# A change to a kernel

A Trainium2 kernel in Tile. Each change is traced through the code before it is run; then its result is given, and at the end why.

## The inputs

From the reference program:

~~~python
kernel_name = 'mk_seq_postln_d1_jaxref_r8_f17f9a'
_drawn_inputs = setup_inputs
def setup_inputs(seed: int=0):
    np.random.seed(seed)
    _w = jnp.asarray
    def _L0_attn_setup():
        import jax, jax.numpy as jnp
        import numpy as np
        H, KV, HD, HID = (32, 8, 128, 512)
        THETA, FACTOR, HI_FF, LO_FF, ORIG_MAX = (500000.0, 8.0, 4.0, 1.0, 1024)
        def _llama3_inv_freq():
            inv = 1.0 / THETA ** (np.arange(0, HD, 2, dtype=np.float64) / HD)
            wavelen = 2.0 * np.pi / inv
            low_wl = ORIG_MAX / LO_FF
            high_wl = ORIG_MAX / HI_FF
            smooth = (ORIG_MAX / wavelen - LO_FF) / (HI_FF - LO_FF)
            scaled = np.where(wavelen > low_wl, inv / FACTOR, inv)
            mid = (wavelen <= low_wl) & (wavelen >= high_wl)
            scaled = np.where(mid, (1 - smooth) * inv / FACTOR + smooth * inv, scaled)
            return scaled.astype(np.float32)
        def _rope_cos_sin(T):
            inv = _llama3_inv_freq()
            pos = np.arange(T, dtype=np.float32)
            freqs = pos[:, None] * inv[None, :]
            emb = np.concatenate([freqs, freqs], axis=-1)
            return (jnp.asarray(np.cos(emb)), jnp.asarray(np.sin(emb)))
        def _rotate_half(x):
            x1, x2 = jnp.split(x, 2, axis=-1)
            return jnp.concatenate([-x2, x1], axis=-1)
        key = jax.random.key(seed)
        ks = jax.random.split(key, 5)
        s = 1.0 / np.sqrt(HID)
        return {'x': jax.random.normal(ks[0], (1, 256, HID), jnp.float32), 'wq': jax.random.normal(ks[1], (HID, H * HD), jnp.float32) * s, 'wk': jax.random.normal(ks[2], (HID, KV * HD), jnp.float32) * s, 'wv': jax.random.normal(ks[3], (HID, KV * HD), jnp.float32) * s, 'wo': jax.random.normal(ks[4], (H * HD, HID), jnp.float32) * s}
    _L0_attn_in = _L0_attn_setup()
    def _L0_ffn_setup():
        import jax, jax.numpy as jnp
        import numpy as np
        RMS_EPS = 1e-05
        key = jax.random.key(seed)
        k1, k2, k3, k4 = jax.random.split(key, 4)
        B, S, H, I = (1, 256, 512, 1792)
        x = jax.random.normal(k1, (B, S, H), dtype=jnp.float32)
        ln_w = jnp.ones((H,), dtype=jnp.float32)
        gate_w = jax.random.normal(k2, (I, H), dtype=jnp.float32) * 0.02
        up_w = jax.random.normal(k3, (I, H), dtype=jnp.float32) * 0.02
        down_w = jax.random.normal(k4, (H, I), dtype=jnp.float32) * 0.02
        return {'x': x, 'ln_w': ln_w, 'gate_w': gate_w, 'up_w': up_w, 'down_w': down_w}
    _L0_ffn_in = _L0_ffn_setup()
    _d = {'L0_attn_x': _L0_attn_in['x'], 'L0_attn_wq': _L0_attn_in['wq'], 'L0_attn_wk': _L0_attn_in['wk'], 'L0_attn_wv': _L0_attn_in['wv'], 'L0_attn_wo': _L0_attn_in['wo'], 'L0_ffn_ln_w': _L0_ffn_in['ln_w'], 'L0_ffn_gate_w': _L0_ffn_in['gate_w'], 'L0_ffn_up_w': _L0_ffn_in['up_w'], 'L0_ffn_down_w': _L0_ffn_in['down_w']}
    _x0 = _d['L0_attn_x']
    _d['L0_attn_x'] = jax.random.normal(jax.random.fold_in(jax.random.key(seed), 1), (1, 1024, 512), dtype=_x0.dtype)
    del _x0
    return _d
def setup_inputs(seed=0):
    import zlib
    import numpy as np
    out = dict(_drawn_inputs(seed))
    spreads = {'L0_ffn_ln_w': (1.0, 0.2)}
    factors = {}
    for name, (base, spread) in spreads.items():
        noise = np.random.default_rng([zlib.crc32(name.encode()), seed]).standard_normal(out[name].shape)
        drawn = base * np.exp(spread * noise) if base else spread * noise
        out[name] = jnp.asarray(drawn.astype(out[name].dtype))
    for name, factor in factors.items():
        out[name] = (out[name] * factor).astype(out[name].dtype)
    return out
~~~

## The kernel

This version passes the check below.

~~~python
import math
from contextlib import ExitStack
import concourse.bass as bass
import concourse.tile as tile
from concourse import mybir
from concourse._compat import with_exitstack
from concourse.masks import make_causal_mask, make_identity
F32 = mybir.dt.float32
AF = mybir.ActivationFunctionType
ALU = mybir.AluOpType
AX = mybir.AxisListType
PSUM = bass.MemoryType.PSUM
P = 128
T = 1024
HID = 512
HEADS = 32
KV = 8
HD = 128
REP = HEADS // KV
INNER = 1792
NT = T // P
NC = HID // P
NI = INNER // P
W = 512
EPS = 1e-5
MASKED = -3.0e38
@with_exitstack
def kernel_body(
    ctx: ExitStack,
    tc: tile.TileContext,
    x: bass.AP,
    wq: bass.AP,
    wk: bass.AP,
    wv: bass.AP,
    wo: bass.AP,
    ln_w: bass.AP,
    gate_t: bass.AP,
    up_t: bass.AP,
    down_t: bass.AP,
    rope_cos: bass.AP,
    rope_sin: bass.AP,
    out: bass.AP,
):
    nc = tc.nc
    scale = 1.0 / math.sqrt(HD)
    const = ctx.enter_context(tc.tile_pool(name="const", bufs=1))
    keep = ctx.enter_context(tc.tile_pool(name="keep", bufs=1))
    wp = ctx.enter_context(tc.tile_pool(name="wp", bufs=5))
    small = ctx.enter_context(tc.tile_pool(name="small", bufs=8))
    ps_s = ctx.enter_context(tc.tile_pool(name="ps_s", bufs=2, space=PSUM))
    ps_t = ctx.enter_context(tc.tile_pool(name="ps_t", bufs=2, space=PSUM))
    ps_m = ctx.enter_context(tc.tile_pool(name="ps_m", bufs=2, space=PSUM))
    def pair(name):
        return ps_s.tile([P, 2 * W], F32, tag="pair", name=name)
    def tbank(name):
        return ps_t.tile([P, 4, P], F32, tag="tbank", name=name)
    def mbank(name):
        return ps_m.tile([P, W], F32, tag="mbank", name=name)
    def stat(tag, name):
        return small.tile([P, 1], F32, tag=tag, name=name)
    def weight(name, src):
        rows, cols = src.shape
        t = wp.tile([P, 4, W], F32, tag="w", name=name)
        nc.sync.dma_start(
            t[:, : rows // P, :cols], src.rearrange("(c p) f -> p c f", p=P)
        )
        return t
    res = [keep.tile([P, HID], F32, tag=f"res{i}", name=f"res{i}") for i in range(NT)]
    for i in range(NT):
        nc.sync.dma_start(res[i], x[i * P : (i + 1) * P, :])
    ident = const.tile([P, P], F32, tag="ident", name="ident")
    make_identity(nc, ident)
    mask = const.tile([P, P], F32, tag="mask", name="mask")
    make_causal_mask(nc, mask, mask_val=MASKED)
    eps = const.tile([P, 1], F32, tag="eps", name="eps")
    nc.gpsimd.memset(eps, EPS)
    lnw = const.tile([P, NC], F32, tag="lnw", name="lnw")
    with ExitStack() as att:
        ap = att.enter_context(tc.tile_pool(name="ap", bufs=1))
        kp = att.enter_context(tc.tile_pool(name="kp", bufs=2))
        qp = att.enter_context(tc.tile_pool(name="qp", bufs=REP + 1))
        pp = att.enter_context(tc.tile_pool(name="pp", bufs=2 * REP))
        tp = att.enter_context(tc.tile_pool(name="tp", bufs=3))
        op = att.enter_context(tc.tile_pool(name="op", bufs=2))
        cos = ap.tile([P, T], F32, tag="cos", name="cos")
        sin = ap.tile([P, T], F32, tag="sin", name="sin")
        xT = ap.tile([P, NC, T], F32, tag="xT", name="xT")
        v = ap.tile([P, NT, KV * HD], F32, tag="v", name="v")
        def group_weights(g):
            wk_g = kp.tile([P, NC, HD], F32, tag="wk", name=f"wk{g}")
            nc.sync.dma_start(
                wk_g,
                wk[:, g * HD : (g + 1) * HD].rearrange("(c p) f -> p c f", p=P),
            )
            cols = slice(g * REP * HD, (g + 1) * REP * HD)
            return wk_g, weight(f"wq{g}", wq[:, cols]), weight(f"wo{g}", wo[cols, :])
        wv_h = [weight("wv0", wv[:, :W])]
        loaded = group_weights(0)
        nc.sync.dma_start(cos, rope_cos)
        nc.sync.dma_start(sin, rope_sin)
        wv_h.append(weight("wv1", wv[:, W:]))
        nc.sync.dma_start(lnw, ln_w.rearrange("(c p) -> p c", p=P))
        for i in range(NT):
            pt = tbank(f"xt_ps{i}")
            for c in range(NC):
                nc.tensor.transpose(pt[:, c, :], res[i][:, c * P : (c + 1) * P], ident)
            nc.vector.tensor_copy(xT[:, :, i * P : (i + 1) * P], pt)
        for h in range(2):
            for j in range(NT):
                pv = mbank(f"v_ps{h}_{j}")
                for c in range(NC):
                    nc.tensor.matmul(
                        pv,
                        lhsT=xT[:, c, j * P : (j + 1) * P],
                        rhs=wv_h[h][:, c, :],
                        start=(c == 0),
                        stop=(c == NC - 1),
                    )
                nc.scalar.copy(v[:, j, h * W : (h + 1) * W], pv)
        def project(dst, w, cols, name):
            for h in range(T // W):
                ts = slice(h * W, (h + 1) * W)
                ps = mbank(f"{name}_ps{h}")
                for c in range(NC):
                    nc.tensor.matmul(
                        ps,
                        lhsT=w[:, c, cols],
                        rhs=xT[:, c, ts],
                        start=(c == 0),
                        stop=(c == NC - 1),
                    )
                a = op.tile([P, W], F32, tag="rope_a", name=f"{name}_a{h}")
                b = op.tile([P, W], F32, tag="rope_b", name=f"{name}_b{h}")
                nc.vector.tensor_tensor(a, ps, cos[:, ts], ALU.mult)
                nc.vector.tensor_tensor(b[:64, :], ps[64:, :], sin[64:, ts], ALU.mult)
                nc.vector.tensor_tensor(b[64:, :], ps[:64, :], sin[:64, ts], ALU.mult)
                nc.gpsimd.tensor_tensor(dst[:, ts], a, b, ALU.add)
        def scores(g, i, h, qT, kT):
            n = (i + 1) * P
            u = f"{g}_{i}_{h}"
            s = pair(f"s{u}")
            for k0 in range(0, n, W):
                k1 = min(n, k0 + W)
                nc.tensor.matmul(
                    s[:, k0:k1],
                    lhsT=qT[:, i * P : (i + 1) * P],
                    rhs=kT[:, k0:k1],
                    start=True,
                    stop=True,
                )
            nc.vector.tensor_tensor(s[:, i * P : n], s[:, i * P : n], mask, ALU.add)
            nmax = stat("nmax", f"nmax{u}")
            nc.vector.tensor_reduce(nmax, s[:, :n], AX.X, ALU.max, negate=True)
            p = pp.tile([P, T], F32, tag="p", name=f"p{u}")
            total = stat("total", f"total{u}")
            nc.scalar.activation(p[:, :n], s[:, :n], AF.Exp, bias=nmax, accum_out=total)
            share = stat("share", f"share{u}")
            nc.vector.reciprocal(share, total)
            nc.gpsimd.tensor_scalar(
                p[:, :n], p[:, :n], share, 1.0, ALU.mult, ALU.mult
            )
            return p
        def values_steps(g, i, probs):
            u = f"{g}_{i}"
            pTs = {}
            o = mbank(f"o{u}")
            oT = op.tile([P, REP, P], F32, tag="oT", name=f"oT{u}")
            def turn(j):
                pt = tbank(f"pt{u}_{j}")
                for h in range(REP):
                    nc.tensor.transpose(
                        pt[:, h, :], probs[h][:, j * P : (j + 1) * P], ident
                    )
                pTs[j] = tp.tile([P, REP, P], F32, tag="pT", name=f"pT{u}_{j}")
                nc.scalar.copy(pTs[j], pt)
            def weigh(j):
                nc.tensor.matmul(
                    o,
                    lhsT=v[:, j, g * HD : (g + 1) * HD],
                    rhs=pTs.pop(j).rearrange("p h q -> p (h q)"),
                    start=(j == 0),
                    stop=(j == i),
                )
                if j == i:
                    nc.vector.tensor_copy(oT.rearrange("p h q -> p (h q)"), o)
            steps = [lambda: turn(0)]
            for j in range(1, i + 1):
                steps.append(lambda j=j: turn(j))
                steps.append(lambda j=j: weigh(j - 1))
            steps.append(lambda: weigh(i))
            return steps, oT
        def project_out(g, i, oT, wo_g):
            y = mbank(f"y{g}_{i}")
            for h in range(REP):
                nc.tensor.matmul(
                    y,
                    lhsT=oT[:, h, :],
                    rhs=wo_g[:, h, :],
                    start=(h == 0),
                    stop=(h == REP - 1),
                )
            nc.vector.tensor_tensor(res[i], y, res[i], ALU.add)
        steps, after, ready = [], None, None
        for g in range(KV):
            wk_g, wq_g, wo_g = loaded
            nc.gpsimd.tensor_scalar(wk_g, wk_g, scale, 1.0, ALU.mult, ALU.mult)
            kT = kp.tile([P, T], F32, tag="kT", name=f"kT{g}")
            project(kT, wk_g, slice(0, HD), f"k{g}")
            qTs = []
            for h in range(REP):
                qTs.append(qp.tile([P, T], F32, tag="qT", name=f"qT{g}_{h}"))
                project(qTs[h], wq_g, slice(h * HD, (h + 1) * HD), f"q{g}_{h}")
            if g + 1 < KV:
                loaded = group_weights(g + 1)
            for i in range(NT):
                probs = []
                for h in range(REP):
                    probs.append(scores(g, i, h, qTs[h], kT))
                    if h == 0 and ready is not None:
                        project_out(*ready)
                        ready = None
                    for step in steps[
                        h * len(steps) // REP : (h + 1) * len(steps) // REP
                    ]:
                        step()
                ready = after
                steps, oT = values_steps(g, i, probs)
                after = (g, i, oT, wo_g)
        if ready is not None:
            project_out(*ready)
        for step in steps:
            step()
        project_out(*after)
    with ExitStack() as ffn:
        fp = ffn.enter_context(tc.tile_pool(name="fp", bufs=1))
        gp = ffn.enter_context(tc.tile_pool(name="gp", bufs=3))
        nT = fp.tile([P, NC, T], F32, tag="nT", name="nT")
        hT = fp.tile([P, NI, T], F32, tag="hT", name="hT")
        def statistics(i, name):
            parts = small.tile([P, 6], F32, tag="bn", name=f"{name}_bn{i}")
            nc.vector.bn_stats(parts, res[i])
            mv = small.tile([P, 2], F32, tag="mv", name=f"{name}_mv{i}")
            nc.vector.bn_aggr(mv, parts)
            return mv
        def rstd(var, factor, name):
            r = stat("rstd", name)
            nc.scalar.activation(r, var, AF.Sqrt, bias=eps, scale=factor)
            nc.vector.reciprocal(r, r)
            return r
        for i in range(NT):
            mv = statistics(i, "ln1")
            r = rstd(mv[:, 1:2], 1.0, f"ln1_r{i}")
            nc.vector.tensor_scalar(
                res[i], res[i], mv[:, 0:1], r, ALU.subtract, ALU.mult
            )
            sq = gp.tile([P, HID], F32, tag="sq", name=f"sq{i}")
            total = stat("total", f"sqsum{i}")
            nc.scalar.activation(sq, res[i], AF.Square, accum_out=total)
            r = rstd(total, 1.0 / HID, f"rms_r{i}")
            n = gp.tile([P, HID], F32, tag="n", name=f"n{i}")
            nc.vector.tensor_scalar(n, res[i], r, None, ALU.mult)
            pt = tbank(f"nt_ps{i}")
            for c in range(NC):
                nc.tensor.transpose(pt[:, c, :], n[:, c * P : (c + 1) * P], ident)
            for c in range(NC):
                nc.vector.tensor_scalar(
                    nT[:, c, i * P : (i + 1) * P],
                    pt[:, c, :],
                    lnw[:, c : c + 1],
                    None,
                    ALU.mult,
                )
        for i0 in range(0, INNER, W):
            i1 = min(INNER, i0 + W)
            wg = weight(f"wg{i0}", gate_t[:, i0:i1])
            wu = weight(f"wu{i0}", up_t[:, i0:i1])
            for m in range(i0 // P, i1 // P):
                cols = slice(m * P - i0, (m + 1) * P - i0)
                for h in range(T // W):
                    ts = slice(h * W, (h + 1) * W)
                    gu = pair(f"gu{m}_{h}")
                    for k, w in enumerate((wg, wu)):
                        for c in range(NC):
                            nc.tensor.matmul(
                                gu[:, k * W : (k + 1) * W],
                                lhsT=w[:, c, cols],
                                rhs=nT[:, c, ts],
                                start=(c == 0),
                                stop=(c == NC - 1),
                            )
                    s = gp.tile([P, W], F32, tag="silu", name=f"silu{m}_{h}")
                    nc.scalar.activation(s, gu[:, :W], AF.Silu)
                    nc.vector.tensor_tensor(hT[:, m, ts], gu[:, W:], s, ALU.mult)
        wd = [
            weight(f"wd{i0}", down_t[i0 : min(INNER, i0 + W), :])
            for i0 in range(0, INNER, W)
        ]
        for i in range(NT):
            y = mbank(f"f{i}")
            for m in range(NI):
                nc.tensor.matmul(
                    y,
                    lhsT=hT[:, m, i * P : (i + 1) * P],
                    rhs=wd[m // 4][:, m % 4, :],
                    start=(m == 0),
                    stop=(m == NI - 1),
                )
            nc.vector.tensor_tensor(res[i], y, res[i], ALU.add)
            mv = statistics(i, "ln2")
            r = rstd(mv[:, 1:2], 1.0, f"ln2_r{i}")
            o = gp.tile([P, HID], F32, tag="o", name=f"o{i}")
            nc.vector.tensor_scalar(o, res[i], mv[:, 0:1], r, ALU.subtract, ALU.mult)
            nc.sync.dma_start(out[i * P : (i + 1) * P, :], o)
def _rope_tables():
    import numpy as np
    theta, factor, hi_ff, lo_ff, orig_max = 500000.0, 8.0, 4.0, 1.0, 1024
    inv = 1.0 / theta ** (np.arange(0, HD, 2, dtype=np.float64) / HD)
    wavelen = 2.0 * np.pi / inv
    low_wl = orig_max / lo_ff
    high_wl = orig_max / hi_ff
    smooth = (orig_max / wavelen - lo_ff) / (hi_ff - lo_ff)
    scaled = np.where(wavelen > low_wl, inv / factor, inv)
    mid = (wavelen <= low_wl) & (wavelen >= high_wl)
    scaled = np.where(mid, (1 - smooth) * inv / factor + smooth * inv, scaled)
    freqs = np.arange(T, dtype=np.float32)[:, None] * scaled.astype(np.float32)[None, :]
    cos, sin = np.cos(freqs).T, np.sin(freqs).T
    return (
        np.ascontiguousarray(np.concatenate([cos, cos])),
        np.ascontiguousarray(np.concatenate([sin, -sin])),
    )
def kernel(**inputs):
    import numpy as np
    from concourse import bacc
    from concourse.bass_utils import run_bass_kernel_spmd
    given = {k: np.asarray(a) for k, a in inputs.items()}
    cos, sin = _rope_tables()
    arrays = {
        "x": given["L0_attn_x"].reshape(T, HID),
        "wq": given["L0_attn_wq"],
        "wk": given["L0_attn_wk"],
        "wv": given["L0_attn_wv"],
        "wo": given["L0_attn_wo"],
        "ln_w": given["L0_ffn_ln_w"],
        "gate_t": given["L0_ffn_gate_w"].T,
        "up_t": given["L0_ffn_up_w"].T,
        "down_t": given["L0_ffn_down_w"].T,
        "rope_cos": cos,
        "rope_sin": sin,
    }
    arrays = {k: np.ascontiguousarray(a) for k, a in arrays.items()}
    nc = bacc.Bacc("TRN2", target_bir_lowering=False, num_devices=1)
    args = [
        nc.dram_tensor(k, a.shape, mybir.dt.from_np(a.dtype), kind="ExternalInput").ap()
        for k, a in arrays.items()
    ]
    out = nc.dram_tensor("out", (T, HID), F32, kind="ExternalOutput").ap()
    with tile.TileContext(nc) as tc:
        kernel_body(tc, *args, out)
    r = run_bass_kernel_spmd(nc, [arrays], core_ids=[0])
    return r.results[0]["out"].reshape(1, T, HID)
~~~

## The check

Each version is built for the chip and then run in the instruction-level simulator with its race detector on. The run must end, and the outputs must be finite and agree with the reference within bounds. A version can fail by a data race, a semaphore race, a deadlock, NaN or inf, wrong values, a read of memory that it has not written, or a refusal by the build. The simulator fills memory that was never written with NaN and refuses most reads of bytes that still belong to an earlier tile. Tile gives a tile its slot at its first write; tiles of one tag take their slots in the order in which the code first writes them, while other ready work may be reordered; a deadlock over slots is found when the kernel is built.

## Change 1, to the kernel above

~~~diff
--- before.py
+++ after.py
@@ -4,7 +4,7 @@
 import concourse.tile as tile
 from concourse import mybir
 from concourse._compat import with_exitstack
-from concourse.masks import make_causal_mask, make_identity
+from concourse.masks import make_identity
 F32 = mybir.dt.float32
 AF = mybir.ActivationFunctionType
 ALU = mybir.AluOpType
@@ -22,6 +22,8 @@
 NC = HID // P
 NI = INNER // P
 W = 512
+Q = 32
+B = P // Q
 EPS = 1e-5
 MASKED = -3.0e38
 @with_exitstack
@@ -45,15 +47,12 @@
     scale = 1.0 / math.sqrt(HD)
     const = ctx.enter_context(tc.tile_pool(name="const", bufs=1))
     keep = ctx.enter_context(tc.tile_pool(name="keep", bufs=1))
-    wp = ctx.enter_context(tc.tile_pool(name="wp", bufs=5))
+    wp = ctx.enter_context(tc.tile_pool(name="wp", bufs=4))
     small = ctx.enter_context(tc.tile_pool(name="small", bufs=8))
     ps_s = ctx.enter_context(tc.tile_pool(name="ps_s", bufs=2, space=PSUM))
-    ps_t = ctx.enter_context(tc.tile_pool(name="ps_t", bufs=2, space=PSUM))
-    ps_m = ctx.enter_context(tc.tile_pool(name="ps_m", bufs=2, space=PSUM))
+    ps_m = ctx.enter_context(tc.tile_pool(name="ps_m", bufs=4, space=PSUM))
     def pair(name):
         return ps_s.tile([P, 2 * W], F32, tag="pair", name=name)
-    def tbank(name):
-        return ps_t.tile([P, 4, P], F32, tag="tbank", name=name)
     def mbank(name):
         return ps_m.tile([P, W], F32, tag="mbank", name=name)
     def stat(tag, name):
@@ -70,53 +69,62 @@
         nc.sync.dma_start(res[i], x[i * P : (i + 1) * P, :])
     ident = const.tile([P, P], F32, tag="ident", name="ident")
     make_identity(nc, ident)
-    mask = const.tile([P, P], F32, tag="mask", name="mask")
-    make_causal_mask(nc, mask, mask_val=MASKED)
+    mask = const.tile([P, Q], F32, tag="mask", name="mask")
+    nc.gpsimd.memset(mask, 0.0)
+    for h in range(REP):
+        nc.gpsimd.affine_select(
+            mask[h * Q : (h + 1) * Q, :],
+            mask[h * Q : (h + 1) * Q, :],
+            pattern=[[-1, Q]],
+            base=0,
+            channel_multiplier=1,
+            compare_op=ALU.is_ge,
+            fill=MASKED,
+        )
     eps = const.tile([P, 1], F32, tag="eps", name="eps")
     nc.gpsimd.memset(eps, EPS)
     lnw = const.tile([P, NC], F32, tag="lnw", name="lnw")
     with ExitStack() as att:
         ap = att.enter_context(tc.tile_pool(name="ap", bufs=1))
-        kp = att.enter_context(tc.tile_pool(name="kp", bufs=2))
-        qp = att.enter_context(tc.tile_pool(name="qp", bufs=REP + 1))
-        pp = att.enter_context(tc.tile_pool(name="pp", bufs=2 * REP))
-        tp = att.enter_context(tc.tile_pool(name="tp", bufs=3))
+        pp = att.enter_context(tc.tile_pool(name="pp", bufs=3))
+        xp = att.enter_context(tc.tile_pool(name="xp", bufs=2))
+        yp = att.enter_context(tc.tile_pool(name="yp", bufs=2))
         op = att.enter_context(tc.tile_pool(name="op", bufs=2))
         cos = ap.tile([P, T], F32, tag="cos", name="cos")
         sin = ap.tile([P, T], F32, tag="sin", name="sin")
         xT = ap.tile([P, NC, T], F32, tag="xT", name="xT")
-        v = ap.tile([P, NT, KV * HD], F32, tag="v", name="v")
         def group_weights(g):
-            wk_g = kp.tile([P, NC, HD], F32, tag="wk", name=f"wk{g}")
+            wk_g = ap.tile([P, NC, HD], F32, tag="wk", name=f"wk{g}")
             nc.sync.dma_start(
                 wk_g,
                 wk[:, g * HD : (g + 1) * HD].rearrange("(c p) f -> p c f", p=P),
             )
             cols = slice(g * REP * HD, (g + 1) * REP * HD)
             return wk_g, weight(f"wq{g}", wq[:, cols]), weight(f"wo{g}", wo[cols, :])
-        wv_h = [weight("wv0", wv[:, :W])]
+        wv_h = weight("wv0", wv[:, :W])
         loaded = group_weights(0)
         nc.sync.dma_start(cos, rope_cos)
         nc.sync.dma_start(sin, rope_sin)
-        wv_h.append(weight("wv1", wv[:, W:]))
         nc.sync.dma_start(lnw, ln_w.rearrange("(c p) -> p c", p=P))
         for i in range(NT):
-            pt = tbank(f"xt_ps{i}")
+            pt = mbank(f"xt_ps{i}").rearrange("p (c t) -> p c t", c=NC)
             for c in range(NC):
                 nc.tensor.transpose(pt[:, c, :], res[i][:, c * P : (c + 1) * P], ident)
             nc.vector.tensor_copy(xT[:, :, i * P : (i + 1) * P], pt)
-        for h in range(2):
+        def values(h, w):
+            v = ap.tile([P, NT, W], F32, tag="v", name=f"v{h}")
             for j in range(NT):
                 pv = mbank(f"v_ps{h}_{j}")
                 for c in range(NC):
                     nc.tensor.matmul(
                         pv,
                         lhsT=xT[:, c, j * P : (j + 1) * P],
-                        rhs=wv_h[h][:, c, :],
+                        rhs=w[:, c, :],
                         start=(c == 0),
                         stop=(c == NC - 1),
                     )
-                nc.scalar.copy(v[:, j, h * W : (h + 1) * W], pv)
+                nc.scalar.copy(v[:, j, :], pv)
+            return v
         def project(dst, w, cols, name):
             for h in range(T // W):
                 ts = slice(h * W, (h + 1) * W)
@@ -134,21 +142,32 @@
                 nc.vector.tensor_tensor(a, ps, cos[:, ts], ALU.mult)
                 nc.vector.tensor_tensor(b[:64, :], ps[64:, :], sin[64:, ts], ALU.mult)
                 nc.vector.tensor_tensor(b[64:, :], ps[:64, :], sin[:64, ts], ALU.mult)
-                nc.gpsimd.tensor_tensor(dst[:, ts], a, b, ALU.add)
-        def scores(g, i, h, qT, kT):
-            n = (i + 1) * P
-            u = f"{g}_{i}_{h}"
+                nc.gpsimd.tensor_tensor(dst(h, a), dst(h, a, a), dst(h, a, b), ALU.add)
+        def keys_at(kT):
+            def at(h, _, src=None):
+                return kT[:, h * W : (h + 1) * W] if src is None else src
+            return at
+        def queries_at(qT, head):
+            def at(h, _, src=None):
+                if src is None:
+                    n = W // Q
+                    return qT[:, h * n : (h + 1) * n, head, :]
+                return src.rearrange("p (n q) -> p n q", q=Q)
+            return at
+        def scores(g, t, qT, kT, x):
+            n = (t + 1) * Q
+            u = f"{g}_{t}"
             s = pair(f"s{u}")
             for k0 in range(0, n, W):
                 k1 = min(n, k0 + W)
                 nc.tensor.matmul(
                     s[:, k0:k1],
-                    lhsT=qT[:, i * P : (i + 1) * P],
+                    lhsT=qT[:, t, :, :].rearrange("p h q -> p (h q)"),
                     rhs=kT[:, k0:k1],
                     start=True,
                     stop=True,
                 )
-            nc.vector.tensor_tensor(s[:, i * P : n], s[:, i * P : n], mask, ALU.add)
+            nc.vector.tensor_tensor(s[:, t * Q : n], s[:, t * Q : n], mask, ALU.add)
             nmax = stat("nmax", f"nmax{u}")
             nc.vector.tensor_reduce(nmax, s[:, :n], AX.X, ALU.max, negate=True)
             p = pp.tile([P, T], F32, tag="p", name=f"p{u}")
@@ -159,36 +178,37 @@
             nc.gpsimd.tensor_scalar(
                 p[:, :n], p[:, :n], share, 1.0, ALU.mult, ALU.mult
             )
-            return p
-        def values_steps(g, i, probs):
+            nc.vector.transpose(
+                x[:, : t + 1, t % B, :],
+                p[:, :n].rearrange("p (b k) -> p b k", k=Q),
+            )
+        def gather(g, i, x):
+            y = yp.tile([P, NT, REP, P], F32, tag="y", name=f"y{g}_{i}")
+            for h in range(REP):
+                for b in range(B):
+                    nc.sync.dma_start(
+                        y[b * Q : (b + 1) * Q, : i + 1, h, :],
+                        x[h * Q : (h + 1) * Q, b : B * (i + 1) : B, :, :].rearrange(
+                            "p j t q -> p j (t q)"
+                        ),
+                    )
+            return y
+        def values_steps(g, i, y, v):
             u = f"{g}_{i}"
-            pTs = {}
             o = mbank(f"o{u}")
             oT = op.tile([P, REP, P], F32, tag="oT", name=f"oT{u}")
-            def turn(j):
-                pt = tbank(f"pt{u}_{j}")
-                for h in range(REP):
-                    nc.tensor.transpose(
-                        pt[:, h, :], probs[h][:, j * P : (j + 1) * P], ident
-                    )
-                pTs[j] = tp.tile([P, REP, P], F32, tag="pT", name=f"pT{u}_{j}")
-                nc.scalar.copy(pTs[j], pt)
+            col = (g % 4) * HD
             def weigh(j):
                 nc.tensor.matmul(
                     o,
-                    lhsT=v[:, j, g * HD : (g + 1) * HD],
-                    rhs=pTs.pop(j).rearrange("p h q -> p (h q)"),
+                    lhsT=v[:, j, col : col + HD],
+                    rhs=y[:, j, :, :].rearrange("p h q -> p (h q)"),
                     start=(j == 0),
                     stop=(j == i),
                 )
                 if j == i:
-                    nc.vector.tensor_copy(oT.rearrange("p h q -> p (h q)"), o)
-            steps = [lambda: turn(0)]
-            for j in range(1, i + 1):
-                steps.append(lambda j=j: turn(j))
-                steps.append(lambda j=j: weigh(j - 1))
-            steps.append(lambda: weigh(i))
-            return steps, oT
+                    nc.scalar.copy(oT.rearrange("p h q -> p (h q)"), o)
+            return [lambda j=j: weigh(j) for j in range(i + 1)], oT
         def project_out(g, i, oT, wo_g):
             y = mbank(f"y{g}_{i}")
             for h in range(REP):
@@ -200,31 +220,39 @@
                     stop=(h == REP - 1),
                 )
             nc.vector.tensor_tensor(res[i], y, res[i], ALU.add)
+        v = values(0, wv_h)
         steps, after, ready = [], None, None
         for g in range(KV):
             wk_g, wq_g, wo_g = loaded
             nc.gpsimd.tensor_scalar(wk_g, wk_g, scale, 1.0, ALU.mult, ALU.mult)
-            kT = kp.tile([P, T], F32, tag="kT", name=f"kT{g}")
-            project(kT, wk_g, slice(0, HD), f"k{g}")
-            qTs = []
+            kT = ap.tile([P, T], F32, tag="kT", name=f"kT{g}")
+            project(keys_at(kT), wk_g, slice(0, HD), f"k{g}")
+            qT = ap.tile([P, T // Q, REP, Q], F32, tag="qT", name=f"qT{g}")
             for h in range(REP):
-                qTs.append(qp.tile([P, T], F32, tag="qT", name=f"qT{g}_{h}"))
-                project(qTs[h], wq_g, slice(h * HD, (h + 1) * HD), f"q{g}_{h}")
+                project(queries_at(qT, h), wq_g, slice(h * HD, (h + 1) * HD), f"q{g}_{h}")
+            if g + 1 == KV // 2:
+                wv_h = weight("wv1", wv[:, W:])
             if g + 1 < KV:
                 loaded = group_weights(g + 1)
             for i in range(NT):
-                probs = []
-                for h in range(REP):
-                    probs.append(scores(g, i, h, qTs[h], kT))
-                    if h == 0 and ready is not None:
+                if g == KV // 2 and i == 1:
+                    v = values(1, wv_h)
+                x = xp.tile([P, T // Q, B, Q], F32, tag="x", name=f"x{g}_{i}")
+                for b in range(1, B):
+                    nc.gpsimd.memset(x[:, i * B + b, :b, :], 0.0)
+                for b in range(B):
+                    scores(g, i * B + b, qT, kT, x)
+                    if b == 0 and ready is not None:
                         project_out(*ready)
                         ready = None
-                    for step in steps[
-                        h * len(steps) // REP : (h + 1) * len(steps) // REP
-                    ]:
-                        step()
+                    if b:
+                        for step in steps[
+                            (b - 1) * len(steps) // 3 : b * len(steps) // 3
+                        ]:
+                            step()
                 ready = after
-                steps, oT = values_steps(g, i, probs)
+                y = gather(g, i, x)
+                steps, oT = values_steps(g, i, y, v)
                 after = (g, i, oT, wo_g)
         if ready is not None:
             project_out(*ready)
@@ -259,7 +287,7 @@
             r = rstd(total, 1.0 / HID, f"rms_r{i}")
             n = gp.tile([P, HID], F32, tag="n", name=f"n{i}")
             nc.vector.tensor_scalar(n, res[i], r, None, ALU.mult)
-            pt = tbank(f"nt_ps{i}")
+            pt = mbank(f"nt_ps{i}").rearrange("p (c t) -> p c t", c=NC)
             for c in range(NC):
                 nc.tensor.transpose(pt[:, c, :], n[:, c * P : (c + 1) * P], ident)
             for c in range(NC):
~~~

### Trace

1. The hunks in order.
 - `make_causal_mask` leaves the import; `Q = 32` and `B = 4` are new.
 - `wp` goes from 5 to 4 slots. `ps_t` goes, and `ps_m` goes from 2 to 4 banks.
 - `mask` becomes [128, 32], built by one memset and four `affine_select` calls.
 - `kp`, `qp` and `tp` go. `pp` has 3 slots, `xp` and `yp` 2 each. `wk`, `kT`, `qT` and `v` now sit in `ap` with bufs=1. `v` holds 512 columns, not 1024.
 - `wv1` is no longer loaded at the start. `values(h, w)` makes one half of `v`.
 - `project` writes through `dst(...)`. `qT` is [128, 32, 4, 32].
 - `scores` takes 32 queries of four heads, and ends in a vector transpose into `x`.
 - `gather` moves `x` to `y` by DMA. `values_steps` reads `y` and a passed `v`.
 - `values(0)` is called before the main loop, and the loop calls `values(1)` at `g == KV // 2 and i == 1`.
 - The FFN transpose takes an `mbank`.

2. PSUM: `pair` is 2 banks × 2 = 4, `mbank` is 1 × 4 = 4. The total is 8, all of the banks.

3. SBUF per partition during attention: res 16384, wp 4×8192 = 32768, ap 4096+4096+16384+16384+2048+4096+16384 = 63488, pp 12288, xp 2×16384 = 32768, yp 32768, op 2×3×2048 = 12288. That sums to 202752. `ident` and `mask` add 640, and the small tiles about 2 KiB. The Trainium skill's SBUF page gives about 208 KiB usable, 212992 bytes, so it fits by more than 5 KiB.

4. Mask: is it causal for each head? Each call covers partitions h*32 to h*32+31 with value `q - k`, keeps where `is_ge` 0, and fills MASKED elsewhere. Row q of each head keeps k ≤ q, provided the channel count starts at the operand's first partition. The memset writes the tile first.

5. `project`: for keys, `dst(h, a)` is `kT[:, h*W:(h+1)*W]` and the sources pass unchanged. For queries, n = 16, and the target `qT[:, h*16:(h+1)*16, head, :]` is [128,16,32]; `a` and `b` are viewed as [128,16,32]. Shapes agree, and all three operands are SBUF, legal for GpSimd. Four heads and two halves cover all of `qT` before any score reads it.

6. `scores` at t=0: n=32, lhsT is [128,128] with column h*32+q, and the mask lands on columns 0:32. At t=16: n=544, matmuls 0:512 and 512:544, mask on 512:544. At t=31: n=1024, mask on 992:1024. No matmul leaves its bank. The transpose gives `x[h*32+k, kb, t%4, q] = p[h*32+q, kb*32+k]` by 32×32 blocks. The Trainium skill gives those blocks for the vector transpose but does not say whether 4-byte elements are allowed.

7. Is every byte of `x` that `gather` reads written? For i, block t%B = b' is written for key blocks 0..4i+b'. Missing are key blocks 4i+b with b > b'. The memsets `x[:, i * B + b, :b, :]` write exactly those. For i=0: kb 1 at t 0, kb 2 at t 0–1, kb 3 at t 0–2. That closes the question.

8. `gather`: slice `b : 4*(i+1) : 4` has i+1 blocks, kb = 4j+b. Target partition b*32+k is the key within chunk j. Sixteen DMAs fill `y[:, :i+1]`, and `weigh(j)` reads j ≤ i only. Both sides keep partitions in dim 0.

9. `wp` with four slots: can the loads stall for ever? At g=1, `wo2` waits for `wo0`, whose last read is `project_out(0,7)` at g=1, i=1. That needs `y(0,7)`, gathered before the waiting load, so no cycle forms. At g=3, live tiles are wo2, wo3, wv1, wq4, and `wo4` waits for `wo2` in the same manner. At g=4, `wo5` waits for `wv1` or `wo3`, both last read at g=4, i=1. Whether this one frees depends on `values(1)` finishing, taken next.

10. `v`, tag "v", bufs=1: who reads the old half after the new one starts? The steps are delayed by one trip. At g=4, i=0 the steps run are those of (3,7), which rightly read the half 0. At the end of that trip `steps, oT = values_steps(g, i, y, v)` is called for (4,0). There `v` is still the half 0 tile, since the reassignment `v = values(1, wv_h)` stands under `i == 1`. The closure keeps the parameter. So (4,0) reads half 0 at `col = (4 % 4) * HD` = 0, which is KV head 0 and not head 4.

11. When does that read run? For (4,0) there is one step. At g=4, i=1 the slices are b=1: 0:0, b=2: 0:0, b=3: 0:1. So `weigh(0)` of (4,0) is traced at b=3, well after `values(1)` at the top of the trip.

12. What does the slot do then? Half 1 takes its slot at its first write, the copy `nc.scalar.copy(v[:, j, :], pv)` for j=0. With one slot it needs half 0 released, and the release comes after all accessors of half 0, the late `weigh` of (4,0) included. So v_ps1_0's copy waits on that matmul.

13. Can the scheduler run that matmul early? It writes `o = mbank("o4_0")`, first written after v_ps1_0..7 in the mbank order. v_ps1_0..3 can take at most the four banks. v_ps1_4 needs a bank, so it needs the copy of v_ps1_0, or of a later one, to finish; each copy writes half 1 and waits. o4_0 therefore never gets a bank before v_ps1_4..7 do. The circle is: copy to half 1 → release of half 0 → `weigh` of (4,0) → bank for o4_0 → v_ps1_4 → copy to half 1. Reordering other ready work cannot break it, since one tag's tiles are first written in code order.

14. Remaining places. `wk`, `kT` and `qT` with one slot are last read in code traced before their next write, as pending steps hold none of them. `yp` with 2 slots: y(g,i) is written after y(g,i-2)'s weighs were traced. `xp` with 2 slots: x is released by its gather, traced one trip earlier than needed. The FFN `mbank` view [128,4,128] fits a bank.

15. Weighing: the stale capture of `v` at g=4, i=0 would alone give wrong values for the first 128 queries of four heads. The single slot of `v` turns it into a cycle over slots, certain on every schedule, and found when the kernel is built, before any value is compared. The 4-byte vector transpose is a lesser doubt, as a build refusal. The forecast is a deadlock over the slots of "v" and "mbank".

Verdict before the run: it deadlocks (chance of passing: 3 in 100).

### Result

The version deadlocked.

~~~text
DeadlockException: Deadlock detected!
Tile wk6_4355 (needed by I-4356, InstDMACopy from kernel.py::98) is waiting for a slot of tag 'wk' of pool 'ap' (bufs=1); all of that tag's slots are held by wk5_3511.
Tile wo5_3515 (needed by I-3516, InstDMACopy from kernel.py::63) is waiting for a slot of tag 'w' of pool 'wp' (bufs=4); all of that tag's slots are held by wo3_1923, wo4_2720, wq5_3513, wv1_2714.
Tile v1_3603 (needed by I-3609, InstTensorCopy from kernel.py::126) is waiting for a slot of tag 'v' of pool 'ap' (bufs=1); all of that tag's slots are held by v0_188.
Tile v_ps1_4_3628 (needed by I-3629, InstMatmult from kernel.py::119) is waiting for a slot of tag 'mbank' of pool 'ps_m' (bufs=4); all of that tag's slots are held by v_ps1_0_3604, v_ps1_1_3610, v_ps1_2_3616, v_ps1_3_3622.
Tile y4_2_3792 (needed by I-3793, InstDMACopy from kernel.py::189) is waiting for a slot of tag 'y' of pool 'yp' (bufs=2); all of that tag's slots are held by y4_0_3584, y4_1_3712.
Tile x4_4_3892 (needed by I-3893, InstMemset from kernel.py::242) is waiting for a slot of tag 'x' of pool 'xp' (bufs=2); all of that tag's slots are held by x4_2_3731, x4_3_3811.
Tile s4_21_4001 (needed by I-4002, InstMatmult from kernel.py::163) is waiting for a slot of tag 'pair' of pool 'ps_s' (bufs=2); all of that tag's slots are held by s4_19_3943, s4_20_3982.
Tile p4_19_3949 (needed by I-3951, InstActivation from kernel.py::175) is waiting for a slot of tag 'p' of pool 'pp' (bufs=3); all of that tag's slots are held by p4_16_3902, p4_17_3921, p4_18_3935.
If the tiles on a line above must be live at the same time, raise bufs= for their tag or give some of them another tag.
  line 385, in kernel: with tile.TileContext(nc) as tc:
~~~

## Trying a fix

Steps 10 to 13 found it: `v1_3603` waits for `v0_188`, while `v_ps1_4_3628` waits behind `v_ps1_0_3604` to `v_ps1_3_3622`. A repair must make half 1 after the weighs of (3,7) are traced and before `values_steps` captures `v` for (4,0).

~~~diff
--- before.py
+++ after.py
@@ -236,6 +236,4 @@
                 loaded = group_weights(g + 1)
             for i in range(NT):
-                if g == KV // 2 and i == 1:
-                    v = values(1, wv_h)
                 x = xp.tile([P, T // Q, B, Q], F32, tag="x", name=f"x{g}_{i}")
                 for b in range(1, B):
@@ -253,4 +251,6 @@
                 ready = after
                 y = gather(g, i, x)
+                if g == KV // 2 and i == 0:
+                    v = values(1, wv_h)
                 steps, oT = values_steps(g, i, y, v)
                 after = (g, i, oT, wo_g)
~~~

All eight weighs of (3,7) now precede `values(1)`, so half 0 can be released without a later bank, and (4,0) captures half 1. `wo5` may wait for `wv1` or `wo3`; neither release needs a gather traced behind it. Slot counts and SBUF space stay as they were. The risk left is what the deadlock hid: the block order of the 4-byte vector transpose, the mask on partition slices, and the gather's access patterns. Chance of passing: 82 in 100.

The patched version passed the check.

The run confirms the repair: no deadlock, and the outputs agree with the reference, with (4,0) now bound to half 1. The patched version was not run on a chip. The patch cures the fault and undoes no part of the change; half 1 still waits for the last read of half 0, as one slot demands. The two moved lines were run together. The try's "A repair must" is too strict: if `weigh` looked up the current `v` when it runs, instead of the one passed to `values_steps`, `weigh(0)` of (4,0) would read half 1 with `values(1)` left at the top of the trip i=1. The code shows no other place to mend.

## Why change 1 failed

The rule is Tile's: as the check says, a slot is taken at the first write, in code order within a tag; and, as step 12 uses, a slot is freed only after all accessors of its tile. Before the change `v` held all 1024 columns and was never replaced, so a delayed step could not bind an old half. The bound operand has its own rule: a closure keeps the tile passed to it, whatever the loop assigns afterwards.

On a chip. The build stops while the instructions are being ordered, so no program exists and nothing reaches a chip.

The trace in hindsight. The cause was right. Step 10 (the captured `v`) with steps 12 and 13 (one slot, four banks) decided it; the message shows both waits. The bank of o4_0 is inferred, not printed. One false claim stands in step 9: "`wo2` waits for `wo0`". At g=1 the holders are wo0, wo1, wq1 and wq2, and wq1 is last read by the g=1 projections traced before the load, so its slot serves.

The second fault named in step 15, the stale half for the first 128 queries of four heads, is absent from the patched version. That version keeps the 32-wide mask and the fp32 vector transpose, so for this check its pass settles the proviso in step 4 and the doubt about 4-byte elements in step 6.

To carry over. When a tile is replaced inside a loop whose reads are deferred in closures, and its tag has no free slot (with bufs=1, always while the old tile is live), list which tile each pending closure has bound at the replacement, and whether its read is traced after the new tile's first write. Then check whether that read needs a slot of a tag that the new tile's producers can fill.
